# A change to a kernel

A Trainium2 kernel in raw Bass. Each change is traced through the code before it is run; then its result is given, and at the end why.

## The inputs

From the reference program:

~~~python
kernel_name = 'mk_seq_preln_d2_jaxref_r8_5a2305'
~~~

The reference program's inputs, by name, type and shape:

~~~text
L0_attn_x: float32 [8, 256, 128]
L0_attn_Wq: float32 [128, 128]
L0_attn_Wk: float32 [128, 128]
L0_attn_Wv: float32 [128, 128]
L0_attn_Wo: float32 [128, 128]
L0_attn_gate_w: float32 [8]
L0_ffn_W1: float32 [128, 512]
L0_ffn_b1: float32 [512]
L0_ffn_W2: float32 [512, 128]
L0_ffn_b2: float32 [128]
L1_attn_ln_g: float32 [128]
L1_attn_ln_b: float32 [128]
L1_attn_Wq: float32 [128, 128]
L1_attn_bq: float32 [128]
L1_attn_Wk: float32 [128, 128]
L1_attn_bk: float32 [128]
L1_attn_Wv: float32 [128, 128]
L1_attn_bv: float32 [128]
L1_ffn_w_gate: int32 [384, 128]
L1_ffn_w_up: int32 [384, 128]
L1_ffn_w_down: int32 [128, 384]
~~~

## The kernel

This version passes the check below. Parts that the changes do not touch are left out, as marked.

~~~python
from contextlib import ExitStack
import numpy as np
import concourse.bass as bass
from concourse import mybir
ALU = mybir.AluOpType
ACT = mybir.ActivationFunctionType
AX = mybir.AxisListType
F32 = mybir.dt.float32
F16 = mybir.dt.float16
BF16 = mybir.dt.bfloat16
I32 = mybir.dt.int32
U32 = mybir.dt.uint32
P = 128
B, S, D = 8, 256, 128
H, HD = 16, 8
TPB = S // P
INTER = 512
NI = INTER // P
HIDDEN = 384
NG = HIDDEN // P
HC = H // 2
LAM = 0.1
HADAMARD = 0.05
EPS = 1e-5
TWO_ONES = 0x3C003C00
SCALE = 1.0 / 127.0
QSCALE = 1.0 / float(np.sqrt(HD))
MROW = 96
RING = 8
ORDER = tuple((n // B, n % B) for n in range(2 * B))
NPH = len(ORDER)
PV = (6, 10, 14)
EARLY = 3
WARM = 20
STEP = ({"oT0": (1, 4), "norm_o": (1, 5), "zg": (1, 6), "z": (1, 7), "zT": (1, 9), "wo": (1, 10), "add_wo": (1, 11),
         "norm1": (1, 12), "xT1": (1, 15), "h0": (2, 1), "relu0": (2, 2), "relu1": (2, 4), "xb": (2, 4), "h1": (2, 5),
         "relu2": (2, 6), "relu3": (2, 7), "fa": (2, 7), "f": (2, 8), "add_f": (2, 9), "bn2": (2, 13), "norm2": (3, 2),
         "xT2": (3, 10), "copy_xT2": (3, 11), "q1": (3, 13), "qk1": (3, 13), "copy_q1": (3, 14), "copy_k1": (3, 14),
         "hi1": (4, 1), "lo1": (4, 10), "v1": (4, 0)},
        {"bv": (0, 10), "oT1": (1, 4), "norm_o": (1, 5), "res": (1, 6), "bn3": (1, 7), "norm3": (1, 8), "xT3": (1, 13), "hi3": (1, 13),
         "lo3": (1, 14), "gu0": (2, 2), "th0": (2, 2), "hidden0": (2, 3), "gu1": (2, 5), "th1": (2, 5), "hidden1": (2, 6),
         "gu2": (2, 9), "th2": (2, 9), "hidden2": (2, 10),
         "dn": (2, 13), "add_dn": (2, 14)})
STEP_OF = {(0, B - 1): {"xT2": (3, 7), "copy_xT2": (3, 8), "q1": (4, 7), "qk1": (4, 7), "copy_q1": (4, 8), "copy_k1": (4, 8),
                        "hi1": (4, 13), "lo1": (4, 14)},
           (1, B - 2): {"oT1": (1, 4), "norm_o": (1, 4), "res": None, "res_v": (1, 4), "bn3": (1, 5), "norm3": None,
                        "rstd3": (1, 5), "norm3_v": (1, 7), "xT3": (1, 12), "hi3": (1, 11), "lo3": (1, 11), "gu0": (1, 15),
                        "gu1": (1, 15), "gu2": (1, 15), "th0": (1, 13), "th1": (1, 14), "th2": (1, 15), "hidden0": (1, 15),
                        "hidden1": (1, 15), "hidden2": (1, 15), "dn": (2, 5), "add_dn": (2, 8)},
           (1, B - 1): {"oT1": (1, 4), "norm_o": (1, 4), "res": None, "res_v": (1, 5), "bn3": (1, 6), "norm3": None,
                        "rstd3": (1, 6), "norm3_v": (1, 7), "xT3": (1, 9), "hi3": (1, 9), "lo3": (1, 10), "gu0": (1, 11),
                        "gu1": (1, 11), "gu2": (1, 11), "th0": (1, 12), "th1": (1, 12), "th2": (1, 12), "hidden0": (1, 13),
                        "hidden1": (1, 13), "hidden2": (1, 13), "dn": (1, 14), "add_dn": (1, 15)}}
BANK = {"oT0": 6, "wo": 7, "xT1": 7, "h0": 7, "h1": 7, "f": 6, "xT2": 6, "qk1": 6,
        "oT1": 6, "xT3": 7, "gu0": 7, "gu1": 7, "gu2": 7, "dn": 6}
BANK_OF = {(1, B - 2): {"oT1": 6, "xT3": 2, "gu0": 7, "gu1": 2, "gu2": 6, "dn": 2},
           (1, B - 1): {"oT1": 7, "xT3": 3, "gu0": 0, "gu1": 1, "gu2": 4, "dn": 5}}
LAST_T = (3, 4, 0, 1)
STAGE_A = {3: dict(bn=None, norm=None, xT=-8, q=-6, k=-5, v=-3, rot_q=-4, rot_k=-3, sq_q=-4, sq_k=-2, hi=-1, lo=1),
           4: dict(bn=-2, norm=0, xT=3, q=5, k=6, v=7, rot_q=7, rot_k=8, sq_q=8, sq_k=10, hi=12, lo=14),
           5: dict(bn=6, norm=10, xT=13, q=15, k=17, v=18, rot_q=18, rot_k=20, sq_q=19, sq_k=21, hi=22, lo=24),
           6: dict(bn=18, norm=22, xT=27, q=28, k=29, v=30, rot_q=30, rot_k=32, sq_q=31, sq_k=33, hi=35, lo=37),
           7: dict(bn=34, norm=39, xT=43, q=44, k=45, v=46, rot_q=46, rot_k=52, sq_q=47, sq_k=53, hi=55, lo=57)}
A_BANK = {3: (6, 6, 7, 6), 4: (6, 6, 7, 6), 5: (6, 7, 6, 7), 6: (6, 6, 7, 6), 7: (6, 6, 7, 6)}
LOADS = {(L, b): (L * B + b - 2, "mid") for L in range(2) for b in range(B) if (L, b) > (0, 1)}
def phase(i):
    return ORDER[i] if 0 <= i < NPH else (None, None)
def when(L, b):
    return ORDER.index((L, b))
def slot_of(L, name, b):
    at = STEP_OF.get((L, b), {}).get(name, STEP[L].get(name)) if L is not None else None
    return None if at is None else H * (when(L, b) + at[0]) + at[1]
def due(L, name, i, s):
    return [b for b in range(B) if slot_of(L, name, b) == H * i + s]
def m1_slot(i):
    return 1 if phase(i - 4)[0] == 1 else 0
def m0_slot(i):
    return 10 if phase(i - 1)[0] == 1 else 9
def last_pv_slot(i):
    return 1 if phase(i - 1)[0] == 1 else 2
def bank_uses():
    uses = []
    for b in range(EARLY):
        p = b % 2
        uses += [(-100 + 4 * b + n, k, (name, b)) for n, (name, k) in
                 enumerate((("xT0", p), ("q", 2 + 3 * p), ("k", 3 + 3 * p), ("v0", 4 + 3 * p)))]
    for b, a in STAGE_A.items():
        uses += [(a[step], k, (name, b)) for name, step, k in zip(("xT0", "q", "k", "v0"), ("xT", "q", "k", "v"), A_BANK[b])]
    for i in range(NPH):
        uses += [(H * (i - 1) + m0_slot(i - 1), 6 if phase(i - 3)[0] == 1 else 7, ("mr0", i)), (H * i + m1_slot(i), 6, ("mr1", i))]
        L, b = ORDER[i]
        uses += [(slot_of(L, name, b), BANK_OF.get((L, b), BANK)[name], (name, b)) for name in BANK if name in STEP[L]]
    place, count, ahead = {}, [0] * 8, [0] * 8
    for at, k, name in sorted(uses):
        count[k] += 1
        place[name] = (k, count[k])
        if at < H:
            ahead[k] = count[k]
    return place, ahead
def head_of_slot(s):
    return 2 * (4 * (s // 8) + s % 4) + (s % 8) // 4
def program(nc, x, w0, tab, small, w1, wint, ident, masks, out):
    with ExitStack() as ctx:
        def sb(name, shape, dt=F32):
            return ctx.enter_context(nc.sbuf_tensor(name, shape, dt))
        def sem(name):
            return ctx.enter_context(nc.semaphore(name))
        scr = [nc.dram_tensor("scr0", [B, 2, 4, P, S], F16, kind="Internal").ap(),
               nc.dram_tensor("scr1", [B, 2, 2, P, S], F16, kind="Internal").ap()]
        NS = [4, 2]
        xs = sb("xs", [P, B * TPB, D])
        W0 = sb("W0", [P, 6 * D + INTER + NI * D])
        TAB = sb("TAB", [P, 2, 2 * S])
        SM = sb("SM", [P, 4 * D + NI + 5])
        W1 = sb("W1", [P, 3 * D])
        WI = sb("WI", [P, 3 * HIDDEN], I32)
        IDF = sb("IDF", [P, P])
        MSF = sb("MSF", [P, 2, P])
        JUNK = sb("JUNK", [P, 3, 3, P], BF16)
        WGU = sb("WGU", [P, 2 * HIDDEN], F16)
        WD = sb("WD", [P, NG, D])
# ... lines 122 to 127 left out
        EPSC = sb("EPSC", [P, 3, TPB])
        NMN = sb("NMN", [P, 4, 2, TPB])
        ZO = sb("ZO", [P, 3])
        STAT = sb("STAT", [P, 4, 2, TPB, 6])
        MV = sb("MV", [P, 4, 2, TPB, 2])
        VE = sb("VE", [P, 4, 2, TPB])
        RS = sb("RS", [P, 4, 2, TPB])
        HOLD = sb("HOLD", [P, 8])
        HELD = sb("HELD", [P, H])
        HELN = sb("HELN", [P, 4, 2])
        XN = [[sb(f"XN{n}{p}", [P, TPB, D]) for p in range(2)] for n in range(4)]
        XT = [[sb(f"XT{n}{p}", [P, S]) for p in range(2)] for n in range(3)]
        XHL = [sb(f"XHL{p}", [P, 2, S], F16) for p in range(2)]
        TQ = [sb(f"TQ{p}", [P, 2, 2 * S]) for p in range(2)]
        QR = [sb(f"QR{p}", [P, 2, 2, S]) for p in range(2)]
        PR = [sb(f"PR{p}", [P, 2, 4, S], F16) for p in range(2)]
        QR1 = [sb(f"QR1{p}", [P, 2, S]) for p in range(2)]
        PR1 = [sb(f"PR1{p}", [P, 2, 2, S], F16) for p in range(2)]
        VA = sb("VA", [P, B * TPB, D])
        VP = [sb(f"VP{p}", [P, TPB, H * 32]) for p in range(2)]
        QS = [sb(f"QS{p}", [P, H, S], F16) for p in range(2)]
        KS = [sb(f"KS{p}", [P, H, S], F16) for p in range(2)]
        PB = sb("PB", [P, RING, 2 * S])
        NM = [sb(f"NM{p}", [P, H, 2]) for p in range(2)]
        MT = [[sb(f"MT{p}{c}", [HC, S], F16) for c in range(2)] for p in range(2)]
        OT = [[sb(f"OT{p}{c}", [P, S]) for c in range(2)] for p in range(2)]
        REC = sb("REC", [P, 16, 2])
        Y = sb("Y", [P, TPB * D])
        ZG = sb("ZG", [P, TPB * D])
        Z = sb("Z", [P, TPB * D])
        ZT = sb("ZT", [P, S])
        HR = sb("HR", [P, NI, S])
        TH = [sb(f"TH{j}", [P, S]) for j in range(NG)]
        GA = [sb(f"GA{j}", [P, S]) for j in range(2)]
        HG = sb("HG", [P, NG, S])
        bank = [ctx.enter_context(nc.psum_tensor(f"bank{n}", [P, 512], F32)) for n in range(8)]
        SB_, TB_, VB_ = bank[0:3], bank[3:5], bank[5]
        place, used = bank_uses()
        s_x = [sem(f"x_loaded_{n}") for n in range(4)]
        s_id, s_wqk, s_wv, s_tab = sem("identity_loaded"), sem("w0_qk_loaded"), sem("w0_v_loaded"), sem("rope_tables_loaded")
        s_msf, s_sm, s_w0 = sem("masks_loaded"), sem("small_loaded"), sem("rest_of_w0_loaded")
# ... lines 169 to 183 left out
        s_rstd = [sem(f"rstd_{n}") for n in range(4)]
        s_xd = sem("normed_0_first")
        s_xn = [sem(f"normed_{n}") for n in range(4)]
# ... lines 187 to 193 left out
        s_mi = [sem(f"maxima_in_{c}") for c in range(2)]
# ... lines 195 to 204 left out
        def filled(name, b):
            k, n = place[name, b]
            return s_fill[k], n
        def emptied(name, b):
            k, n = place[name, b]
            return s_free[k], n
        def empties(name, b):
            return s_free[place[name, b][0]], 1
        def psum(name, b):
            return bank[place[name, b][0]]
        def xt_(b):
            return xs[:, b * TPB:(b + 1) * TPB, :]
        def va_(b):
            return VA[:, b * TPB:(b + 1) * TPB, :]
        def halves(t):
            return t[:, 0:S].rearrange("q (t d) -> q t d", t=TPB)
        def upper(t):
            return t[:, S:2 * S].rearrange("q (t d) -> q t d", t=TPB)
        def row(r):
            return r.rearrange("q (o d) -> q o d", o=1).to_broadcast([P, TPB, D])
        @block.sync
        def _(sp):
            x_tiles = x.rearrange("b (t p) d -> p (b t) d", p=P)
            def load_x(n, lo, hi):
                sp.dma_start(xs[:, lo * TPB:hi * TPB], x_tiles[:, lo * TPB:hi * TPB]).then_inc(s_x[n], 16)
            load_x(0, 0, 1)
            sp.dma_start(IDF[:, :], ident).then_inc(s_id, 16)
            sp.dma_start(W0[:, 0:4 * D], w0[:, 0:4 * D]).then_inc(s_wqk, 16)
            load_x(1, 1, 2)
            sp.dma_start(TAB[:, :, :], tab).then_inc(s_tab, 16)
            sp.dma_start(W0[:, 4 * D:5 * D], w0[:, 4 * D:5 * D]).then_inc(s_wv, 16)
            load_x(2, 2, 4)
            sp.dma_start(MSF[:, :, :], masks).then_inc(s_msf, 16)
            load_x(3, 4, 8)
            sp.dma_start(SM[:, :], small).then_inc(s_sm, 16)
            sp.dma_start(W0[:, 5 * D:], w0[:, 5 * D:]).then_inc(s_w0, 16)
            sp.dma_start(W1[:, :], w1).then_inc(s_w1, 16)
            sp.dma_start(WI[:, :], wint).then_inc(s_wi, 16)
            def load_stack(L, b, c):
                p, R = b % 2, NS[L] * HD
                h = R // 2
                cs = slice(HC * c, HC * (c + 1))
                if (L, b) < (0, 2):
                    sp.wait_ge(s_init[p], 2)
                    sp.wait_ge(s_ones[p], 1)
                else:
                    sp.wait_ge(s_t, H * (when(L, b) - 2) + HC * (c + 1))
                if L == 1 and b < 2:
                    n = (NS[0] - NS[1]) * HD * 3 // 2
                    sp.dma_start(KS[p][R + h:R + h + n, cs], QS[p][MROW + 1:MROW + 1 + n, cs]).then_inc(s_st[L][p][c], 16)
                sq, sk = [scr[L][b:b + 1, n].rearrange("o s (d h) t -> (o s d) h t", h=H) for n in range(2)]
                sp.wait_ge(s_scr[L][p][0], 16 * (b // 2 + 1))
                sp.dma_start(QS[p][0:R, cs], sq[:, cs]).then_inc(s_st[L][p][c], 16)
                sp.dma_start(QS[p][R:R + h, cs], sq[0:h, cs]).then_inc(s_st[L][p][c], 16)
                sp.wait_ge(s_scr[L][p][1], 16 * (b // 2 + 1))
                sp.dma_start(KS[p][0:h, cs], sk[0:h, cs]).then_inc(s_st[L][p][c], 16)
                sp.dma_start(KS[p][h:h + R, cs], sk[:, cs]).then_inc(s_st[L][p][c], 16)
            def store0(b):
                for n in range(2):
                    sp.wait_ge(s_lo, 2 * b + n + 1)
                    sp.dma_start(scr[0][b:b + 1, n].rearrange("o s f t -> f (o s) t"),
                                 PR[b % 2][:, n]).then_inc(s_scr[0][b % 2][n], 16)
            def store1(b):
                sp.wait_ge(s_lo1, b + 1)
                for n in range(2):
                    sp.dma_start(scr[1][b:b + 1, n].rearrange("o s f t -> f (o s) t"),
                                 PR1[b % 2][:, n]).then_inc(s_scr[1][b % 2][n], 16)
            def load_max(i, c):
                L, b = ORDER[i]
                sp.wait_ge(*emptied(f"mr{c}", i))
                sp.dma_start(QS[b % 2][MROW:MROW + 1, HC * c:HC * (c + 1), :], MT[i % 2][c][:, :]).then_inc(s_mi[c], 16)
            def store_out(b):
                sp.wait_ge(*emptied("dn", b))
                sp.dma_start(out[b:b + 1].rearrange("o (t p) d -> p (o t) d", p=P), xt_(b)).then_inc(s_out, 16)
            store0(0)
            for c in range(2):
                load_stack(0, 0, c)
# ... lines 282 to 286 left out
            for i in range(-1, NPH + 3):
# ... lines 288 to 309 left out
                for (L, b), (j, place_) in LOADS.items():
                    if j == i and place_ == "late":
                        load_stack(L, b, 0)
            sp.wait_ge(s_out, 16 * B)
        @block.gpsimd
        def _(pool):
            for n, v in enumerate((EPS, -0.5, -1.0)):
                pool.memset(EPSC[:, n], v).then_inc(s_eps, 1)
            pool.wait_ge(s_eps, 3)
            pool.memset(KS[0][MROW:P].bitcast(U32), TWO_ONES).then_inc(s_ones[0], 1)
            pool.wait_ge(s_ones[0], 1)
            def rstd(n, b):
                p, chain = b % 2, s_rstd[n]
                pool.wait_ge(s_var[n], b + 1)
                pool.tensor_tensor(VE[:, n, p], MV[:, n, p, :, 1], EPSC[:, 0], ALU.add).then_inc(chain, 1)
                pool.tensor_tensor(NMN[:, n, p], MV[:, n, p, :, 0], EPSC[:, 2], ALU.mult).then_inc(chain, 1)
                pool.wait_ge(chain, 3 * b + 2)
                pool.tensor_tensor(RS[:, n, p], VE[:, n, p], EPSC[:, 1], ALU.pow).then_inc(chain, 1)
            def norm(n, b):
                p = b % 2
                rstd(n, b)
                pool.wait_ge(s_rstd[n], 3 * b + 3)
                for t in range(TPB):
                    ins = pool.tensor_scalar(XN[n][p][:, t], xs[:, b * TPB + t], NMN[:, n, p, t:t + 1],
                                             RS[:, n, p, t:t + 1], ALU.add, ALU.mult)
                ins.then_inc(s_xn[n], 1)
            def rotate(b, n):
                pool.wait_ge(*emptied("qk"[n], b))
                if b >= 2:
                    pool.wait_ge(s_lo, 2 * b - 2)
                p = b % 2
                pool.tensor_tensor(QR[p][:, n, 0], TQ[p][:, n, 0:S], TQ[p][:, n, S:2 * S], ALU.add).then_inc(s_rot, 1)
# ... lines 342 to 354 left out
            def cut(i, s):
                pool.wait_ge(s_e, H * i + s + 1)
                pool.tensor_tensor(HELD[:, s:s + 1], EPSC[:, 0, 0:1], EPSC[:, 0, 0:1], ALU.add)
                r = s % RING
                pr = PB[:, r - 1:r + 1].rearrange("q u (n k) -> q (u n) k", n=2)[:, :, 0:P]
                pool.affine_select(out=pr, in_=pr, compare_op=ALU.is_ge, fill=0.0, base=0, pattern=[[0, 4], [1, P]],
                                   channel_multiplier=-1).then_inc(s_cut, 1)
# ... lines 362 to 371 left out
            for i in range(-1, NPH + 2):
                for s in range(H):
                    if phase(i)[0] == 0 and s % 2 == 1:
                        cut(i, s)
                    for b in due(0, "zg", i, s):
                        pool.wait_ge(*emptied("oT0", b))
                        pool.tensor_tensor(halves(ZG), halves(Y), row(gate_row), ALU.mult).then_inc(s_zg, 1)
                    for b in due(1, "res", i, s):
                        pool.wait_ge(*emptied("oT1", b))
                        pool.wait_ge(s_bv, b + 1)
                        pool.tensor_tensor(xt_(b), xt_(b), halves(Y), ALU.add).then_inc(s_res, 1)
                    for b in due(1, "norm3", i, s):
                        norm(3, b)
                    for b in due(1, "rstd3", i, s):
                        rstd(3, b)
                    for b in due(0, "norm1", i, s):
                        norm(1, b)
                    for b in due(0, "xb", i, s):
                        pool.wait_ge(s_xn[1], b + 1)
                        pool.tensor_tensor(xt_(b), xt_(b), row(b2_row), ALU.add).then_inc(s_xb, 1)
                    for b in due(0, "norm2", i, s):
                        norm(2, b)
                    for b in due(1, "bv", i, s):
                        pool.wait_ge(s_xn[2], b + 1)
                        pool.tensor_tensor(xt_(b), xt_(b), row(bv_row), ALU.add).then_inc(s_bv, 1)
                    for b in due(0, "lo1", i, s):
                        pool.wait_ge(s_hi1, b + 1)
                        pool.tensor_tensor(PR1[b % 2][:, :, 1], QR1[b % 2][:, :, :], PR1[b % 2][:, :, 0],
                                           ALU.subtract).then_inc(s_lo1, 1)
                    if s == 8 and i + 1 < NPH:
                        spread_v(i + 1)
# ... lines 403 to 416 left out
        def _(act):
            act.wait_ge(s_zo, 3)
            def fill(dst, k):
                shape = list(dst.shape)
                src = ZO[0:shape[0], k:k + 1]
                return act.copy(dst, src.to_broadcast(shape))
            def clear(t, done):
                fill(t.rearrange("q h t -> q (h t)").bitcast(F32), 0).then_inc(done, 1)
            def copy_xt(b):
                act.wait_ge(*filled("xT0", b))
                act.copy(XT[0][b % 2][:, :], psum("xT0", b)[:, 0:S]).then_inc(*empties("xT0", b))
            def square(b, n):
                p = b % 2
                act.wait_ge(s_rot, 2 * b + n + 1)
                act.activation(QR[p][:, n, 1], QR[p][:, n, 0], ACT.Square,
                               scale=float(np.sqrt(LAM / QSCALE)) if n == 0 else 1.0).then_inc(s_sq, 1)
            def copy_v(b):
                act.wait_ge(*filled("v0", b))
                act.copy(va_(b), halves(psum("v0", b))).then_inc(*empties("v0", b))
            def high(b, n):
                p = b % 2
                if b >= 2:
                    act.wait_ge(s_scr[0][p][n], 16 * (b // 2))
                act.wait_ge(s_sq, 2 * b + n + 1)
                act.copy(PR[p][:, n, 0:2], QR[p][:, n]).then_inc(s_hi, 1)
            clear(QS[0][:, :, :], s_init[0])
            clear(KS[0][0:MROW], s_init[0])
            copy_xt(0)
            fill(KS[1][MROW:P].rearrange("q h t -> q (h t)").bitcast(F32), 2).then_inc(s_ones[1], 1)
            copy_xt(1)
            for b in range(EARLY):
# ... lines 448 to 455 left out
            def scored(i, s):
                return bank[LAST_T[s % 4]] if i == NPH - 1 else TB_[s % 2]
            def exp(i, s):
                act.wait_ge(s_t, H * i + s + 1)
                if 4 * i + s // 4 >= 2:
                    act.wait_ge(s_pv, 4 * i + s // 4 - 1)
                n = 384 if ORDER[i][0] == 0 else 512
                act.activation(PB[:, s % RING, 0:n], scored(i, s)[:, 0:n], ACT.Exp).then_inc(s_e, 1)
            def row_max(i, c):
                act.wait_ge(*filled(f"mr{c}", i))
                act.copy(MT[i % 2][c][:, :], psum(f"mr{c}", i)[0:HC, 0:S]).then_inc(*empties(f"mr{c}", i))
            def evac_o(i, c):
                act.wait_ge(s_pv, 4 * i + 2 * c + 2)
                act.copy(OT[i % 2][c][:, :], VB_[:, 0:S]).then_inc(s_o, 1)
            def relu(b, n):
                m = psum(f"h{n // 2}", b)
                if n % 2 == 0:
                    act.wait_ge(*filled(f"h{n // 2}", b))
                ins = act.activation(HR[:, n], m[:, (n % 2) * S:(n % 2 + 1) * S], ACT.Relu, bias=b1_col[:, n:n + 1])
                if n % 2 == 1:
                    ins.then_inc(*empties(f"h{n // 2}", b))
            for i in range(-1, NPH + 2):
                for s in range(H):
                    if s == last_pv_slot(i) + 1 and 0 <= i - 1 < NPH:
                        evac_o(i - 1, 1)
                    for b in due(0, "copy_xT2", i, s):
                        act.wait_ge(*filled("xT2", b))
                        act.activation(XT[2][b % 2][:, :], psum("xT2", b)[:, 0:S], ACT.Identity, bias=b_col,
                                       scale=g_col).then_inc(*empties("xT2", b))
                    if 0 <= i < NPH:
                        exp(i, s)
                    if s == 11 and 0 <= i < NPH:
                        evac_o(i, 0)
                    for b in due(0, "v1", i, s):
                        act.wait_ge(*filled("mr1", i))
                        act.copy(va_(b), upper(psum("mr1", i)))
                    if s == m1_slot(i) and 0 <= i < NPH:
                        row_max(i, 1)
# ... lines 494 to 501 left out
                    for b in due(0, "xT1", i, s):
                        act.wait_ge(*filled("xT1", b))
                        act.copy(XT[1][b % 2][:, :], psum("xT1", b)[:, 0:S]).then_inc(*empties("xT1", b))
                    for b in due(0, "copy_q1", i, s):
                        act.wait_ge(*filled("qk1", b))
# ... lines 507 to 509 left out
                    for b in due(0, "copy_k1", i, s):
                        act.activation(QR1[b % 2][:, 1], psum("qk1", b)[:, S:2 * S], ACT.Identity,
                                       bias=bk_col).then_inc(*empties("qk1", b))
                    for b in due(0, "hi1", i, s):
                        if b >= 2:
                            for n in range(2):
                                act.wait_ge(s_scr[1][b % 2][n], 16 * (b // 2))
                        act.wait_ge(*emptied("qk1", b))
                        act.copy(PR1[b % 2][:, :, 0], QR1[b % 2][:, :, :]).then_inc(s_hi1, 1)
                    for b in due(1, "hi3", i, s):
                        act.wait_ge(*filled("xT3", b))
                        act.copy(XHL[b % 2][:, 0], psum("xT3", b)[:, 0:S]).then_inc(s_xhi, 1)
                    for j in range(NG):
                        for b in due(1, f"th{j}", i, s):
                            act.wait_ge(*filled(f"gu{j}", b))
                            act.activation(TH[j][:, :], psum(f"gu{j}", b)[:, 0:S], ACT.Tanh, scale=0.5 * SCALE).then_inc(s_th, 1)
                    for b, a in STAGE_A.items():
                        if a["xT"] == H * i + s:
# ... lines 528 to 537 left out
        def _(dve):
# ... lines 539 to 541 left out
            dve.memset(ZO[:, 2:3].bitcast(U32), TWO_ONES).then_inc(s_zo, 1)
            dve.memset(QS[1][:, :].bitcast(U32), 0).then_inc(s_init[1], 1)
            def held(k):
                dve.memset(HOLD[:, k:k + 1], 0.0)
            def variance(n, b):
                p, chain = b % 2, s_stat[n]
                for t in range(TPB):
                    dve.bn_stats(STAT[:, n, p, t], xs[:, b * TPB + t]).then_inc(chain, 1)
                dve.wait_ge(chain, TPB * (b + 1))
                held(n)
                for t in range(TPB):
                    ins = dve.bn_aggr(MV[:, n, p, t], STAT[:, n, p, t])
                ins.then_inc(s_var[n], 1)
            def normalise(b):
                p = b % 2
                dve.wait_ge(s_rstd[0], 3 * b + 3)
                for t in range(TPB):
                    ins = dve.tensor_scalar(XN[0][p][:, t], xs[:, b * TPB + t], MV[:, 0, p, t, 0:1], RS[:, 0, p, t:t + 1],
                                            ALU.subtract, ALU.mult)
                ins.then_inc(s_xd, 1)
            def normalise3(b):
                p = b % 2
                dve.wait_ge(s_rstd[3], 3 * b + 3)
                for t in range(TPB):
                    ins = dve.tensor_scalar(XN[3][p][:, t], xs[:, b * TPB + t], MV[:, 3, p, t, 0:1], RS[:, 3, p, t:t + 1],
                                            ALU.subtract, ALU.mult)
                ins.then_inc(s_xn[3], 1)
            def product(b, n):
                p, name = b % 2, "qk"[n]
                dve.wait_ge(*filled(name, b))
                dve.tensor_tensor(TQ[p][:, n], psum(name, b)[:, :], TAB[:, n], ALU.mult).then_inc(*empties(name, b))
            def low(b, n):
                p = b % 2
                dve.wait_ge(s_hi, 2 * b + n + 1)
                dve.tensor_tensor(PR[p][:, n, 2:4], QR[p][:, n], PR[p][:, n, 0:2], ALU.subtract).then_inc(s_lo, 1)
            dve.wait_ge(s_x[0], 16)
            variance(0, 0)
            dve.memset(KS[1][0:MROW, 0:HC].bitcast(U32), 0)
            normalise(0)
            dve.wait_ge(s_x[1], 16)
            variance(0, 1)
            dve.memset(KS[1][0:MROW, HC:H].bitcast(U32), 0).then_inc(s_init[1], 1)
            normalise(1)
            dve.wait_ge(s_tab, 16)
            product(0, 0)
            dve.wait_ge(s_x[2], 16)
            variance(0, 2)
            product(0, 1)
            low(0, 0)
            product(1, 0)
            low(0, 1)
            normalise(2)
            product(1, 1)
            variance(0, 3)
            low(1, 0)
            low(1, 1)
            for n in range(2):
                product(2, n)
# ... lines 600 to 602 left out
            def maximum(i, s):
                g = H * i + s
                m, o = NM[i % 2], SB_[g % 3]
                dve.wait_ge(s_s, g + 1)
                if ORDER[i][0] == 0:
                    dve.tensor_tensor_reduce(JUNK[:, g % 3, 0], o[:, 0:P], MSF[:, 1], -1.0, 3e38, ALU.add, ALU.min,
                                             accum_out=m[:, s, 0:1])
                    dve.tensor_tensor_reduce(JUNK[:, g % 3, 1:3], o[:, P:3 * P].rearrange("q (n k) -> q n k", n=2), MSF[:, :], -1.0,
                                             3e38, ALU.add, ALU.min, accum_out=m[:, s, 1:2]).then_inc(s_mx, 1)
                else:
                    dve.tensor_reduce(m[:, s, 0:2], o[:, :].rearrange("q (n k) -> q n k", n=2), AX.X, ALU.max,
                                      negate=True).then_inc(s_mx, 1)
            def norm_o(L, c):
                o = psum(f"oT{L}", c)[:, :].rearrange("q (n r) -> q n r", r=32)
                dve.wait_ge(*filled(f"oT{L}", c))
                dve.reciprocal(REC[:, :, :], o[:, :, 16:18]).then_inc(s_rec[L], 1)
                dve.wait_ge(s_rec[L], c + 1)
                dve.tensor_tensor(Y[:, :].rearrange("q (n e d) -> q n e d", e=2, d=HD),
                                  o[:, :, 0:16].rearrange("q n (e d) -> q n e d", e=2),
                                  REC[:, :, :].rearrange("q n (e o) -> q n e o", o=1).to_broadcast([P, 16, 2, HD]),
                                  ALU.mult).then_inc(*empties(f"oT{L}", c))
            def add_stream(name, c):
                dve.wait_ge(*filled(name, c))
                dve.tensor_tensor(xt_(c), xt_(c), halves(psum(name, c)), ALU.add).then_inc(*empties(name, c))
            def hidden(c, j):
                m = psum(f"gu{j}", c)
                dve.wait_ge(s_th, NG * c + j + 1)
                dve.scalar_tensor_tensor(out=GA[j % 2][:, :], in0=TH[j][:, :], scalar=1.0, in1=m[:, 0:S],
                                         op0=ALU.add, op1=ALU.mult).then_inc(s_ga, 1)
                dve.wait_ge(s_ga, NG * c + j + 1)
                dve.tensor_tensor(HG[:, j], GA[j % 2][:, :], m[:, S:2 * S], ALU.mult).then_inc(*empties(f"gu{j}", c))
            for i in range(-1, NPH + 2):
                for s in range(H):
                    if i + 1 < NPH:
                        maximum(i + 1, s)
                    for L in range(2):
                        for b in due(L, "norm_o", i, s):
                            norm_o(L, b)
                    for b in due(0, "z", i, s):
                        dve.wait_ge(s_zg, b + 1)
                        dve.scalar_tensor_tensor(out=Z[:, :], in0=ZG[:, :], scalar=1.0, in1=Y[:, :],
                                                 op0=ALU.add, op1=ALU.mult).then_inc(s_z, 1)
                    for b in due(1, "res_v", i, s):
                        dve.wait_ge(s_bv, b + 1)
                        dve.wait_ge(*emptied("oT1", b))
                        dve.tensor_tensor(xt_(b), xt_(b), halves(Y), ALU.add).then_inc(s_res, 1)
                    for b in due(1, "bn3", i, s):
                        dve.wait_ge(s_res, b + 1)
                        held(7)
                        variance(3, b)
                    for b in due(1, "norm3_v", i, s):
                        normalise3(b)
                    for b in due(0, "add_f", i, s):
                        dve.wait_ge(s_xb, b + 1)
                        add_stream("f", b)
                    for b in due(0, "add_wo", i, s):
                        add_stream("wo", b)
                        dve.wait_ge(*emptied("wo", b))
                        held(5)
                        variance(1, b)
                    for b in due(0, "bn2", i, s):
                        dve.wait_ge(*emptied("f", b))
                        held(6)
                        variance(2, b)
                    for b in due(1, "lo3", i, s):
                        dve.wait_ge(s_xhi, b + 1)
                        dve.tensor_tensor(XHL[b % 2][:, 1], psum("xT3", b)[:, 0:S], XHL[b % 2][:, 0],
                                          ALU.subtract).then_inc(*empties("xT3", b))
                    for j in range(NG):
                        for b in due(1, f"hidden{j}", i, s):
# ... lines 673 to 686 left out
                    if i == 0 and s == 4:
                        dve.wait_ge(s_sm, 16)
                        dve.tensor_scalar(bqs_col, bq_col, QSCALE, None, ALU.mult).then_inc(s_prep, 1)
                        dve.tensor_scalar(gate_row, gate_row, HADAMARD, None, ALU.mult).then_inc(s_prep, 1)
                    if i == 2 and s == 1:
                        dve.wait_ge(s_wi, 16)
                        dve.tensor_copy(WGU[:, :], WI[:, 0:2 * HIDDEN]).then_inc(s_wprep, 1)
                    if i == 2 and s == 12:
                        dve.tensor_scalar(WD[:, :, :], WI[:, 2 * HIDDEN:].rearrange("p (n d) -> p n d", n=NG),
                                          0.5 * SCALE * SCALE * SCALE, None, ALU.mult).then_inc(s_wprep, 1)
        @block.tensor
        def _(pe):
            count = [0] * 8
            def into(name, b):
                k, n = place[name, b]
                count[k] += 1
                assert count[k] == n, (name, b)
                if n > 1:
                    pe.wait_ge(s_free[k], n - 1)
                return bank[k]
            def fills(name, b):
                return s_fill[place[name, b][0]], 1
            def norm_t(name, n, b):
                m = into(name, b)
                for t in range(TPB):
                    ins = pe.transpose(m[:, t * P:(t + 1) * P], XN[n][b % 2][:, t], IDF[:, :])
                ins.then_inc(*fills(name, b))
            def norm_t0(b):
                if b < EARLY:
                    pe.wait_ge(s_xd, b + 1)
                else:
                    pe.wait_ge(s_xn[0], b + 1 - EARLY)
                norm_t("xT0", 0, b)
            def project(b, n):
                pe.wait_ge(*emptied("xT0", b))
                m = into("qk"[n], b)
                for half, w in enumerate(((wq, wrq), (wk, wrk))[n]):
                    ins = pe.matmul(m[:, half * S:(half + 1) * S], w, XT[0][b % 2][:, :], start=True, stop=True)
                ins.then_inc(*fills("qk"[n], b))
            def project_v(b):
                m = into("v0", b)
                for t in range(TPB):
                    ins = pe.matmul(m[:, t * D:(t + 1) * D], XT[0][b % 2][:, t * P:(t + 1) * P], wv, start=True, stop=True)
                ins.then_inc(*fills("v0", b))
            pe.wait_ge(s_warm, 1)
            for _ in range(WARM):
# ... lines 733 to 746 left out
            def scores(i, s):
                (L, b), g = ORDER[i], H * i + s
                p = b % 2
                if s % HC == 0:
                    pe.wait_ge(s_st[L][p][s // HC], 64 * (b // 2 + 1) + 16 * L)
                if g >= 3:
                    pe.wait_ge(s_mx, g - 2)
# ... lines 754 to 758 left out
                    pe.matmul(o[:, 0:S], q[:, 0:P], k[:, :], start=True, stop=True)
                    ins = pe.matmul(o[:, S:2 * S], q[:, P:2 * P], k[:, :], start=True, stop=True)
                ins.then_inc(s_s, 1)
            def max_rows(i, c, m):
                pe.wait_ge(s_mx, H * i + HC * (c + 1))
                cs = slice(HC * c, HC * (c + 1))
                pe.transpose(m[0:HC, 0:P], NM[i % 2][:, cs, 0], IDF[:, :])
                pe.transpose(m[0:HC, P:2 * P], NM[i % 2][:, cs, 1], IDF[:, :]).then_inc(*fills(f"mr{c}", i))
            def shifted(i, s):
                (L, b), g = ORDER[i], H * i + s
                if s % HC == 0:
                    pe.wait_ge(s_mi[s // HC], 16 * (i + 1))
                o = TB_[s % 2]
                if i == NPH - 1:
                    o = bank[LAST_T[s % 4]]
                    if s in (2, 3):
                        pe.wait_ge(s_mx, H * NPH)
                    else:
                        pe.wait_ge(s_e, g - 1 if s < 2 else g - 3)
                elif g >= 2:
                    pe.wait_ge(s_e, g - 1)
                q, k = QS[b % 2][:, s], KS[b % 2][:, s]
                pe.matmul(o[:, 0:S], k[:, 0:P], q[:, :], start=True, stop=True)
                if L == 0:
                    ins = pe.matmul(o[:, S:S + P], k[:, P:2 * P], q[:, P:2 * P], start=True, stop=True)
                else:
                    ins = pe.matmul(o[:, S:2 * S], k[:, P:2 * P], q[:, :], start=True, stop=True)
                ins.then_inc(s_t, 1)
            def pv(i, g):
                L, b = ORDER[i]
                if L == 0:
                    pe.wait_ge(s_cut, HC * b + 2 * g + 2)
                else:
                    pe.wait_ge(s_e, H * i + 4 * g + 4)
# ... lines 793 to 807 left out
            def turn_o(L, c):
                i = when(L, c)
                pe.wait_ge(s_o, 2 * i + 2)
                m = into(f"oT{L}", c)
                for t in range(TPB):
                    for k in range(2):
                        ins = pe.transpose(m[:, (2 * t + k) * P:(2 * t + k + 1) * P],
                                           OT[i % 2][k][:, t * P:(t + 1) * P], IDF[:, :])
                ins.then_inc(*fills(f"oT{L}", c))
            def turn_z(c, m):
                pe.wait_ge(s_z, c + 1)
                for t in range(TPB):
                    pe.transpose(m[:, S + t * P:S + (t + 1) * P], Z[:, t * D:(t + 1) * D], IDF[:, :])
            def project_o(c):
                pe.wait_ge(*emptied("mr0", when(0, c) + 2))
                m = into("wo", c)
                for t in range(TPB):
                    ins = pe.matmul(m[:, t * D:(t + 1) * D], ZT[:, t * P:(t + 1) * P], wo, start=True, stop=True)
                ins.then_inc(*fills("wo", c))
            def ffn0_in(c, h):
                pe.wait_ge(*emptied("xT1", c))
                m = into(f"h{h}", c)
                for j in range(2):
                    n = 2 * h + j
                    ins = pe.matmul(m[:, j * S:(j + 1) * S], wi1[:, n * P:(n + 1) * P], XT[1][c % 2][:, :],
                                    start=True, stop=True)
                ins.then_inc(*fills(f"h{h}", c))
            def ffn0_out(c, h):
                if h == 0:
                    m = into("f", c)
                else:
                    pe.wait_ge(*emptied("h1", c))
                    m = psum("f", c)
                for t in range(TPB):
                    for n in (2 * h, 2 * h + 1):
                        ins = pe.matmul(m[:, t * D:(t + 1) * D], HR[:, n, t * P:(t + 1) * P], wi2[:, n],
                                        start=(t == 0 and n == 0), stop=(n == NI - 1), skip_group_check=True)
                if h == 1:
                    ins.then_inc(*fills("f", c))
            def project1(c, n):
                if n == 0:
                    pe.wait_ge(*emptied("xT2", c))
                    m = into("qk1", c)
                else:
                    m = psum("qk1", c)
                ins = pe.matmul(m[:, n * S:(n + 1) * S], W1[:, n * D:(n + 1) * D], XT[2][c % 2][:, :], start=True, stop=True)
                if n == 1:
                    ins.then_inc(*fills("qk1", c))
            def project1_v(c, m):
                pe.wait_ge(*emptied("xT2", c))
                for t in range(TPB):
                    pe.matmul(m[:, S + t * D:S + (t + 1) * D], XT[2][c % 2][:, t * P:(t + 1) * P], W1[:, 2 * D:3 * D],
                              start=True, stop=True)
            def ffn1_in(c, j):
                if j == 0:
                    pe.wait_ge(*emptied("xT3", c))
                if c >= B - 2:
                    pe.wait_ge(s_mx, H * NPH)
                if c == B - 1:
                    pe.wait_ge(s_e, H * NPH)
                m = into(f"gu{j}", c)
                for n in range(2):
                    w = WGU[:, n * HIDDEN + j * P:n * HIDDEN + (j + 1) * P]
                    for k in range(2):
                        ins = pe.matmul(m[:, n * S:(n + 1) * S], w, XHL[c % 2][:, k], start=(k == 0), stop=(k == 1))
                ins.then_inc(*fills(f"gu{j}", c))
            def ffn1_out(c):
                m = into("dn", c)
                for n in range(NG):
                    pe.wait_ge(*emptied(f"gu{n}", c))
                    for t in range(TPB):
                        ins = pe.matmul(m[:, t * D:(t + 1) * D], HG[:, n, t * P:(t + 1) * P], WD[:, n],
                                        start=(t == 0 and n == 0), stop=(n == NG - 1), skip_group_check=True)
                ins.then_inc(*fills("dn", c))
            for i in range(-1, NPH + 2):
                if i == 0:
                    for k in range(3, 6):
                        pe.wait_ge(s_free[k], used[k])
# ... lines 886 to 891 left out
                for s in range(H):
# ... lines 893 to 915 left out
                    for b in due(0, "xT1", i, s):
                        pe.wait_ge(s_xn[1], b + 1)
                        norm_t("xT1", 1, b)
                    for h in range(2):
# ... lines 920 to 924 left out
                    for b in due(0, "xT2", i, s):
                        pe.wait_ge(s_xn[2], b + 1)
                        norm_t("xT2", 2, b)
                    for n, name in enumerate(("q1", "qk1")):
# ... lines 929 to 946 left out
def _program_inputs(inputs):
# ... lines 948 to 963 left out
    def rows(v):
        return np.broadcast_to(v[None, :], (P, D))
    def col(v):
        return v.reshape(-1, P).T
    small = np.concatenate([rows(np.tile(a["L0_attn_gate_w"], H)), rows(a["L0_ffn_b2"]), rows(a["L1_attn_bv"]),
# ... lines 969 to 977 left out
def kernel(**inputs):
    from concourse import bacc
    from concourse.bass_utils import run_bass_kernel_spmd
    nc = bacc.Bacc("TRN2", target_bir_lowering=False, num_devices=1)
    arrays = _program_inputs(inputs)
    args = {n: nc.dram_tensor(f"in_{n}", v.shape, mybir.dt.from_np(v.dtype), kind="ExternalInput").ap()
            for n, v in arrays.items()}
    out = nc.dram_tensor("out_x", (B, S, D), F32, kind="ExternalOutput").ap()
    program(nc, *args.values(), out)
    r = run_bass_kernel_spmd(nc, [{f"in_{n}": v for n, v in arrays.items()}], core_ids=[0])
    return r.results[0]["out_x"]
~~~

## The check

Each version is built for the chip and then run in the instruction-level simulator with its race detector on. The run must end, and the outputs must be finite and agree with the reference within bounds. A version can fail by a data race, a semaphore race, a deadlock, NaN or inf, wrong values, a read of memory that it has not written, or a refusal by the build. The simulator fills memory that was never written with NaN and refuses most reads of bytes that still belong to an earlier tile.

## Change 1, to the kernel above

~~~diff
--- before.py
+++ after.py
@@ -33,8 +33,8 @@
 EARLY = 3
 WARM = 20
 STEP = ({"oT0": (1, 4), "norm_o": (1, 5), "zg": (1, 6), "z": (1, 7), "zT": (1, 9), "wo": (1, 10), "add_wo": (1, 11),
-         "norm1": (1, 12), "xT1": (1, 15), "h0": (2, 1), "relu0": (2, 2), "relu1": (2, 4), "xb": (2, 4), "h1": (2, 5),
-         "relu2": (2, 6), "relu3": (2, 7), "fa": (2, 7), "f": (2, 8), "add_f": (2, 9), "bn2": (2, 13), "norm2": (3, 2),
+         "rstd1": (1, 12), "norm1": (1, 13), "xT1": (2, 0), "h0": (2, 2), "relu0": (2, 3), "relu1": (2, 4), "xb": (2, 4),
+         "h1": (2, 6), "relu2": (2, 7), "relu3": (2, 8), "fa": (2, 8), "f": (2, 9), "add_f": (2, 10), "bn2": (3, 0), "norm2": (3, 2),
          "xT2": (3, 10), "copy_xT2": (3, 11), "q1": (3, 13), "qk1": (3, 13), "copy_q1": (3, 14), "copy_k1": (3, 14),
          "hi1": (4, 1), "lo1": (4, 10), "v1": (4, 0)},
         {"bv": (0, 10), "oT1": (1, 4), "norm_o": (1, 5), "res": (1, 6), "bn3": (1, 7), "norm3": (1, 8), "xT3": (1, 13), "hi3": (1, 13),
@@ -43,17 +43,19 @@
          "dn": (2, 13), "add_dn": (2, 14)})
 STEP_OF = {(0, B - 1): {"xT2": (3, 7), "copy_xT2": (3, 8), "q1": (4, 7), "qk1": (4, 7), "copy_q1": (4, 8), "copy_k1": (4, 8),
                         "hi1": (4, 13), "lo1": (4, 14)},
+           (1, B - 3): {"dn": (3, 5), "add_dn": (3, 7)},
            (1, B - 2): {"oT1": (1, 4), "norm_o": (1, 4), "res": None, "res_v": (1, 4), "bn3": (1, 5), "norm3": None,
                         "rstd3": (1, 5), "norm3_v": (1, 7), "xT3": (1, 12), "hi3": (1, 11), "lo3": (1, 11), "gu0": (1, 15),
-                        "gu1": (1, 15), "gu2": (1, 15), "th0": (1, 13), "th1": (1, 14), "th2": (1, 15), "hidden0": (1, 15),
-                        "hidden1": (1, 15), "hidden2": (1, 15), "dn": (2, 5), "add_dn": (2, 8)},
+                        "gu1": (2, 2), "gu2": (2, 4), "th0": (1, 15), "th1": (2, 3), "th2": (2, 4), "hidden0": (2, 0),
+                        "hidden1": (2, 7), "hidden2": (2, 9), "dn": (2, 12), "add_dn": (2, 14)},
            (1, B - 1): {"oT1": (1, 4), "norm_o": (1, 4), "res": None, "res_v": (1, 5), "bn3": (1, 6), "norm3": None,
-                        "rstd3": (1, 6), "norm3_v": (1, 7), "xT3": (1, 9), "hi3": (1, 9), "lo3": (1, 10), "gu0": (1, 11),
+                        "rstd3": (1, 6), "norm3_v": (1, 8), "xT3": (1, 9), "hi3": (1, 9), "lo3": (1, 10), "gu0": (1, 11),
                         "gu1": (1, 11), "gu2": (1, 11), "th0": (1, 12), "th1": (1, 12), "th2": (1, 12), "hidden0": (1, 13),
                         "hidden1": (1, 13), "hidden2": (1, 13), "dn": (1, 14), "add_dn": (1, 15)}}
 BANK = {"oT0": 6, "wo": 7, "xT1": 7, "h0": 7, "h1": 7, "f": 6, "xT2": 6, "qk1": 6,
         "oT1": 6, "xT3": 7, "gu0": 7, "gu1": 7, "gu2": 7, "dn": 6}
-BANK_OF = {(1, B - 2): {"oT1": 6, "xT3": 2, "gu0": 7, "gu1": 2, "gu2": 6, "dn": 2},
+BANK_OF = {(1, B - 3): {**BANK, "gu1": 2},
+           (1, B - 2): {"oT1": 6, "xT3": 2, "gu0": 7, "gu1": 2, "gu2": 6, "dn": 2},
            (1, B - 1): {"oT1": 7, "xT3": 3, "gu0": 0, "gu1": 1, "gu2": 4, "dn": 5}}
 LAST_T = (3, 4, 0, 1)
 STAGE_A = {3: dict(bn=None, norm=None, xT=-8, q=-6, k=-5, v=-3, rot_q=-4, rot_k=-3, sq_q=-4, sq_k=-2, hi=-1, lo=1),
@@ -149,7 +151,7 @@
         KS = [sb(f"KS{p}", [P, H, S], F16) for p in range(2)]
         PB = sb("PB", [P, RING, 2 * S])
         NM = [sb(f"NM{p}", [P, H, 2]) for p in range(2)]
-        MT = [[sb(f"MT{p}{c}", [HC, S], F16) for c in range(2)] for p in range(2)]
+        MT = [[sb(f"MT{p}{c}", [HC * TPB, P], F16) for c in range(2)] for p in range(2)]
         OT = [[sb(f"OT{p}{c}", [P, S]) for c in range(2)] for p in range(2)]
         REC = sb("REC", [P, 16, 2])
         Y = sb("Y", [P, TPB * D])
@@ -159,7 +161,7 @@
         HR = sb("HR", [P, NI, S])
         TH = [sb(f"TH{j}", [P, S]) for j in range(NG)]
         GA = [sb(f"GA{j}", [P, S]) for j in range(2)]
-        HG = sb("HG", [P, NG, S])
+        HG = [sb(f"HG{p}", [P, NG, S]) for p in range(2)]
         bank = [ctx.enter_context(nc.psum_tensor(f"bank{n}", [P, 512], F32)) for n in range(8)]
         SB_, TB_, VB_ = bank[0:3], bank[3:5], bank[5]
         place, used = bank_uses()
@@ -272,7 +274,8 @@
             def load_max(i, c):
                 L, b = ORDER[i]
                 sp.wait_ge(*emptied(f"mr{c}", i))
-                sp.dma_start(QS[b % 2][MROW:MROW + 1, HC * c:HC * (c + 1), :], MT[i % 2][c][:, :]).then_inc(s_mi[c], 16)
+                row = QS[b % 2][MROW:MROW + 1, HC * c:HC * (c + 1), :].rearrange("o h (t q) -> o (h t) q", t=TPB)
+                sp.dma_start(row, MT[i % 2][c][:, :]).then_inc(s_mi[c], 16)
             def store_out(b):
                 sp.wait_ge(*emptied("dn", b))
                 sp.dma_start(out[b:b + 1].rearrange("o (t p) d -> p (o t) d", p=P), xt_(b)).then_inc(s_out, 16)
@@ -384,8 +387,8 @@
                         norm(3, b)
                     for b in due(1, "rstd3", i, s):
                         rstd(3, b)
-                    for b in due(0, "norm1", i, s):
-                        norm(1, b)
+                    for b in due(0, "rstd1", i, s):
+                        rstd(1, b)
                     for b in due(0, "xb", i, s):
                         pool.wait_ge(s_xn[1], b + 1)
                         pool.tensor_tensor(xt_(b), xt_(b), row(b2_row), ALU.add).then_inc(s_xb, 1)
@@ -463,7 +466,7 @@
                 act.activation(PB[:, s % RING, 0:n], scored(i, s)[:, 0:n], ACT.Exp).then_inc(s_e, 1)
             def row_max(i, c):
                 act.wait_ge(*filled(f"mr{c}", i))
-                act.copy(MT[i % 2][c][:, :], psum(f"mr{c}", i)[0:HC, 0:S]).then_inc(*empties(f"mr{c}", i))
+                act.copy(MT[i % 2][c][:, :], psum(f"mr{c}", i)[0:HC * TPB, 0:P]).then_inc(*empties(f"mr{c}", i))
             def evac_o(i, c):
                 act.wait_ge(s_pv, 4 * i + 2 * c + 2)
                 act.copy(OT[i % 2][c][:, :], VB_[:, 0:S]).then_inc(s_o, 1)
@@ -484,7 +487,7 @@
                                        scale=g_col).then_inc(*empties("xT2", b))
                     if 0 <= i < NPH:
                         exp(i, s)
-                    if s == 11 and 0 <= i < NPH:
+                    if s == 12 and 0 <= i < NPH:
                         evac_o(i, 0)
                     for b in due(0, "v1", i, s):
                         act.wait_ge(*filled("mr1", i))
@@ -552,20 +555,13 @@
                 for t in range(TPB):
                     ins = dve.bn_aggr(MV[:, n, p, t], STAT[:, n, p, t])
                 ins.then_inc(s_var[n], 1)
-            def normalise(b):
+            def normalise(n, b, done):
                 p = b % 2
-                dve.wait_ge(s_rstd[0], 3 * b + 3)
-                for t in range(TPB):
-                    ins = dve.tensor_scalar(XN[0][p][:, t], xs[:, b * TPB + t], MV[:, 0, p, t, 0:1], RS[:, 0, p, t:t + 1],
+                dve.wait_ge(s_rstd[n], 3 * b + 3)
+                for t in range(TPB):
+                    ins = dve.tensor_scalar(XN[n][p][:, t], xs[:, b * TPB + t], MV[:, n, p, t, 0:1], RS[:, n, p, t:t + 1],
                                             ALU.subtract, ALU.mult)
-                ins.then_inc(s_xd, 1)
-            def normalise3(b):
-                p = b % 2
-                dve.wait_ge(s_rstd[3], 3 * b + 3)
-                for t in range(TPB):
-                    ins = dve.tensor_scalar(XN[3][p][:, t], xs[:, b * TPB + t], MV[:, 3, p, t, 0:1], RS[:, 3, p, t:t + 1],
-                                            ALU.subtract, ALU.mult)
-                ins.then_inc(s_xn[3], 1)
+                ins.then_inc(done, 1)
             def product(b, n):
                 p, name = b % 2, "qk"[n]
                 dve.wait_ge(*filled(name, b))
@@ -577,11 +573,11 @@
             dve.wait_ge(s_x[0], 16)
             variance(0, 0)
             dve.memset(KS[1][0:MROW, 0:HC].bitcast(U32), 0)
-            normalise(0)
+            normalise(0, 0, s_xd)
             dve.wait_ge(s_x[1], 16)
             variance(0, 1)
             dve.memset(KS[1][0:MROW, HC:H].bitcast(U32), 0).then_inc(s_init[1], 1)
-            normalise(1)
+            normalise(0, 1, s_xd)
             dve.wait_ge(s_tab, 16)
             product(0, 0)
             dve.wait_ge(s_x[2], 16)
@@ -590,7 +586,7 @@
             low(0, 0)
             product(1, 0)
             low(0, 1)
-            normalise(2)
+            normalise(0, 2, s_xd)
             product(1, 1)
             variance(0, 3)
             low(1, 0)
@@ -630,7 +626,7 @@
                 dve.scalar_tensor_tensor(out=GA[j % 2][:, :], in0=TH[j][:, :], scalar=1.0, in1=m[:, 0:S],
                                          op0=ALU.add, op1=ALU.mult).then_inc(s_ga, 1)
                 dve.wait_ge(s_ga, NG * c + j + 1)
-                dve.tensor_tensor(HG[:, j], GA[j % 2][:, :], m[:, S:2 * S], ALU.mult).then_inc(*empties(f"gu{j}", c))
+                dve.tensor_tensor(HG[c % 2][:, j], GA[j % 2][:, :], m[:, S:2 * S], ALU.mult).then_inc(*empties(f"gu{j}", c))
             for i in range(-1, NPH + 2):
                 for s in range(H):
                     if i + 1 < NPH:
@@ -651,7 +647,7 @@
                         held(7)
                         variance(3, b)
                     for b in due(1, "norm3_v", i, s):
-                        normalise3(b)
+                        normalise(3, b, s_xn[3])
                     for b in due(0, "add_f", i, s):
                         dve.wait_ge(s_xb, b + 1)
                         add_stream("f", b)
@@ -660,6 +656,8 @@
                         dve.wait_ge(*emptied("wo", b))
                         held(5)
                         variance(1, b)
+                    for b in due(0, "norm1", i, s):
+                        normalise(1, b, s_xn[1])
                     for b in due(0, "bn2", i, s):
                         dve.wait_ge(*emptied("f", b))
                         held(6)
@@ -762,8 +760,8 @@
             def max_rows(i, c, m):
                 pe.wait_ge(s_mx, H * i + HC * (c + 1))
                 cs = slice(HC * c, HC * (c + 1))
-                pe.transpose(m[0:HC, 0:P], NM[i % 2][:, cs, 0], IDF[:, :])
-                pe.transpose(m[0:HC, P:2 * P], NM[i % 2][:, cs, 1], IDF[:, :]).then_inc(*fills(f"mr{c}", i))
+                pe.transpose(m[0:HC * TPB, 0:P], NM[i % 2][:, cs].rearrange("q h t -> q (h t)"),
+                             IDF[:, :]).then_inc(*fills(f"mr{c}", i))
             def shifted(i, s):
                 (L, b), g = ORDER[i], H * i + s
                 if s % HC == 0:
@@ -861,7 +859,7 @@
             def ffn1_in(c, j):
                 if j == 0:
                     pe.wait_ge(*emptied("xT3", c))
-                if c >= B - 2:
+                if c >= B - 3:
                     pe.wait_ge(s_mx, H * NPH)
                 if c == B - 1:
                     pe.wait_ge(s_e, H * NPH)
@@ -876,7 +874,7 @@
                 for n in range(NG):
                     pe.wait_ge(*emptied(f"gu{n}", c))
                     for t in range(TPB):
-                        ins = pe.matmul(m[:, t * D:(t + 1) * D], HG[:, n, t * P:(t + 1) * P], WD[:, n],
+                        ins = pe.matmul(m[:, t * D:(t + 1) * D], HG[c % 2][:, n, t * P:(t + 1) * P], WD[:, n],
                                         start=(t == 0 and n == 0), stop=(n == NG - 1), skip_group_check=True)
                 ins.then_inc(*fills("dn", c))
             for i in range(-1, NPH + 2):
~~~

### Trace

1. The hunks, in order.
 - `STEP`: adds "rstd1" (1,12); moves norm1 to (1,13), xT1 to (2,0), h0/relu0/h1/relu2/relu3/fa/f/add_f one slot later, bn2 to (3,0). Banks 6 and 7.
 - `STEP_OF`: (1,5) gets dn (3,5) and add_dn (3,7). (1,6) moves gu1, gu2, th*, hidden*, dn, add_dn. (1,7) moves norm3_v to (1,8).
 - `BANK_OF`: (1,5) puts gu1 in bank 2.
 - `MT` becomes [16,128]; `HG` becomes two buffers.
 - `load_max` writes through a rearranged row; `row_max` copies [16,128]; `max_rows` does one transpose.
 - gpsimd: `norm(1, b)` becomes `rstd(1, b)`; DVE gains `normalise(1, b, s_xn[1])`; the two normalise functions merge.
 - `evac_o(i, 0)` moves from slot 11 to 12.
 - `ffn1_in` waits on s_mx from c >= 5; `ffn1_out` reads `HG[c % 2]`.

2. Maxima path. `NM[i % 2][:, cs]` is [128,8,2], and "q h t -> q (h t)" gives 16 contiguous columns. The transpose gives row 2h+t, column q, in m[0:16, 0:128]. `row_max` copies exactly those 16 rows into MT. The destination "o h (t q) -> o (h t) q" is [1,16,128] with strides h = 256 and t = 128, so row 2h+t lands at h, t*128+q, the same bytes as before. The local name `row` in `load_max` hides the helper only inside that function. Is MT reused too early? Phase i's copy needs `filled(f"mr{c}", i)`, and PE reaches that fill after `pe.wait_ge(s_mi[s // HC], 16 * (i - 2 + 1))` of phase i-2, so the DMA has read MT. It closes.

3. norm1 on DVE. Pool: `pool.wait_ge(s_var[1], b + 1)`, then three increments of s_rstd[1]. DVE: `dve.wait_ge(s_rstd[n], 3 * b + 3)`. For b=0 that is 3, for b=3 it is 12, for b=7 it is 24; three per batch, so it agrees.
 Could pool overwrite RS[1][p] for b+2 while DVE still reads it? Pool waits for s_var[1] at b+3, which DVE increments after normalise(1, b). Could PE still read XN[1][p] of b when b+2 writes it? DVE has passed `filled("wo", b + 2)`, a bank 7 fill that PE makes after xT1(b). xb writes xs only after `s_xn[1]`, now a DVE increment after both reads. All three close.

4. Layer 0 banks. For b=0: wo 26, xT1 32, h0 34, h1 38 on bank 7; f 41 on bank 6. Stage A has k(6) at 29 on bank 7, and xT(7) 43, q 44 on bank 6, so no order clash arises. For b=7: wo 138, xT1 144, h0 146, h1 150, then mr0(10) at 154 and layer 1's xT3(0) at 157. h1 waits for h0 to be freed by relu1 at slot 4, and f waits on `emptied("h1", c)` from relu3 at slot 8. f of b is at slot 9 and xT2 of b-1 at slot 10, with add_f in DVE slot 10. xT2 then needs DVE's slot 10, which needs scores of that slot. Where scores is issued inside the PE slot is left out, so nothing is concluded there.

5. evac_o(i, 0) in slot 12 follows `exp(i, 12)`, which waits for s_pv >= 4i+2, the same value evac_o needs. The pv at slot 10 gives it; the next pv into bank 5 is at slot 14. No cycle shows in printed lines.

6. HG. It grows by 3*256*4 = 3072 bytes, and MT shrinks by 4*256 = 1024; the growth is small. Writer `HG[c % 2][:, j]` and reader `HG[c % 2][:, n, ...]` use the same parity. It closes.

7. Tail slots, with when(1,5)=13, when(1,6)=14, when(1,7)=15 and slot = 16*(when+a)+s.
 - b=5: gu0 242 (bank 7), gu1 245 (bank 2), gu2 249 (bank 7), dn 16*16+5 = 261 (bank 6), add_dn 263.
 - b=6: oT1 244 (bank 6), xT3 252 (bank 2), gu0 255 (bank 7), gu1 258 (bank 2), gu2 16*16+4 = 260 (bank 6), hidden0 256, hidden1 263, hidden2 16*16+9 = 265, dn 268 (bank 2), add_dn 270.
 - b=7: oT1 260 (bank 7), xT3 265 (bank 3), gu* 267 (banks 0, 1, 4), dn 270 (bank 5).

8. Bank 2. It was a score bank, read by DVE maxima. gu1(5) is its first placed use, so `into` has no free wait. `if c >= B - 3: pe.wait_ge(s_mx, H * NPH)` requires all 256 maxima; DVE issues phase 15's in i=14, and PE is at i=15. Then gu1(5) 245, xT3(6) 252, gu1(6) 258, dn(6) 268, each waiting for the one before. hidden1(5) at 246 frees the first. Bank 2 closes.

9. Bank 6. The late sorted uses are mr1(15) 241, oT1(6) 244, gu2(6) 260, dn(5) 261. Call the count of gu2(6) n; dn(5) is n+1. Does dn(5) wait for something DVE does later than add_dn(5)? PE, in `ffn1_out(5)`: `m = into("dn", c)`, which issues `pe.wait_ge(s_free[k], n - 1)`; with dn's own count n+1 the wait is for n. The n-th free of bank 6 is gu2(6)'s, whose sole increment is in `hidden(6, 2)`: `.then_inc(*empties(f"gu{j}", c))`, at DVE slot 265.
 The other side: add_dn(5) is due at DVE slot 263, and `add_stream` begins with `dve.wait_ge(*filled(name, c))`, that is s_fill[6] >= n+1. dn(5) is the final use of bank 6, so only PE's `ins.then_inc(*fills("dn", c))` for c=5 can bring the count there.
 DVE walks its slots in order, and 263 comes before 265. PE therefore waits for hidden2(6), which stands behind add_dn(5), which waits for PE. That is a cycle.

10. Does anything break the cycle? PE could avoid it only by issuing dn(5) before gu2(6), but then `assert count[k] == n` fails, because place comes from the sorted slots. The text that issues add_dn is left out; its slot comes from the table, and every printed DVE step uses `due`. The old table had dn(5) at 253 and add_dn(5) at 254, both before gu2(6) at 255, so the wait could be met. The Trainium skill's page on the architecture says engines have their own streams and meet only through semaphores, so no other event releases either one. gu2(6) itself can run: oT1(6) was emptied by norm_o at 244, and gu2(6) fills normally.

11. Weighing. The maxima layout, norm1 transfer, bank 2 loan and HG split all close. The bank 6 cycle is met on every schedule, at phase 16: PE stands at dn(5), DVE at add_dn(5), and stores of the last batches never become ready. No printed line shows an earlier race. The forecast is a deadlock.

Verdict before the run: it deadlocks (chance of passing: 5 in 100).

### Result

The version deadlocked.

~~~text
DeadlockException: Deadlock detected!
simulate(): machine quiescent with 21 timeline(s) still parked — deadlock:
  core 0 I-2276: parked on SemWait { wait: SyncWait { sync_type: semaphore, id: 118, ant_name: Some("bank3_filled"), wait_mode: sem_ge_imm, wait_value: Some(3), wait_reg: None }, receive_overhead_ns: 8 }
  core 0 I-3515: parked on SemWait { wait: SyncWait { sync_type: semaphore, id: 121, ant_name: Some("bank6_filled"), wait_mode: sem_ge_imm, wait_value: Some(82), wait_reg: None }, receive_overhead_ns: 7 }
[cut]
~~~

## Trying a fix

Step 9 found this fault. Recounted, bank 6 has 82 uses, so `bank6_filled` at 82 is `add_dn` of batch 5; `bank3_filled` at 3 is `xT3` of batch 7, stalled downstream. Both `dn` and `add_dn` must precede slot 260; the other 19 waits are cut.

~~~diff
--- before.py
+++ after.py
@@ -44,5 +44,5 @@
 STEP_OF = {(0, B - 1): {"xT2": (3, 7), "copy_xT2": (3, 8), "q1": (4, 7), "qk1": (4, 7), "copy_q1": (4, 8), "copy_k1": (4, 8),
                         "hi1": (4, 13), "lo1": (4, 14)},
-           (1, B - 3): {"dn": (3, 5), "add_dn": (3, 7)},
+           (1, B - 3): {"dn": (3, 2), "add_dn": (3, 3)},
            (1, B - 2): {"oT1": (1, 4), "norm_o": (1, 4), "res": None, "res_v": (1, 4), "bn3": (1, 5), "norm3": None,
                         "rstd3": (1, 5), "norm3_v": (1, 7), "xT3": (1, 12), "hi3": (1, 11), "lo3": (1, 11), "gu0": (1, 15),
~~~

`dn` of batch 5 moves to slot 258 and its add to 259, still in phase 16. It becomes use 81 of bank 6, and `gu2` of batch 6 becomes use 82, waiting only for that add. Since 259 precedes `norm_o` of batch 7, the left-out order inside PE's slot 260 cannot close another cycle. `hidden2` of batch 5, at 250, supplies `HG` in time. The risk is a fault beyond the stall, in the last two batches, or a left-out line. Chance of passing: 85 in 100.

The patched version passed the check.

The passing run confirms that the move cures the cycle; the patched version was not run on a chip. It gives up part of the deferral: `add_dn` of batch 5 moves from 263 to 259. "must precede slot 260" is too strong: at 260 the add depends on a left-out order, and another bank would also serve. "waiting only for that add" is false: `ffn1_in` also waits for `s_mx`.

## Why change 1 failed

A fill of a shared bank may wait only for releases that the releasing engine reaches without needing that fill or a later one. The rule comes from `into` and the in-order slot loops; before the change the table order protected these lines. A chip would hang too: the Trainium skill's overview says engines synchronize only through semaphores, and these waits cannot be met.

The trace in hindsight. The forecast was right, and by the true cause. Step 9 decided it; its n is 81. Step 10's reasoning on the old slots 253, 254 and 255 also holds, and the patched version restores that order with later slots.

Step 8 is false in "first placed use, so `into` has no free wait": early q(0) and q(2) also use bank 2, so gu1(5) is third and waits for 2 frees. Step 10 is false in "every printed DVE step uses `due`": `maximum(i + 1, s)` and the `s_prep` and `s_wprep` preparations do not. Step 10 also took add_dn's place from the table because its lines are left out; the message supports that. Step 4's open point is settled by the failing run: DVE reached add_dn(5) at slot 263, past every add_f, so no xT2 fill deadlocked there.

To carry over. When a table edit moves fills or releases of a shared PSUM bank, list that bank's uses in sorted order and check that each fill's preceding release comes, on the releasing engine, before any wait there that needs this fill or a later one, of this bank or another.
